# A change to a kernel

A Trainium2 kernel in raw Bass. Each change is traced through the code before it is run; then its result is given, and at the end why.

## The inputs

The reference program's inputs, by name, type and shape:

~~~text
x: float32 [6250, 128]
src: int32 [106250]
dst: int32 [106250]
edge_type_4: int32 [106250]
edge_weight: float32 [106250]
L0_gnn_W: float32 [128, 128]
L0_gnn_b: float32 [128]
L1_gnn_W1: float32 [4, 256, 128]
L1_gnn_b1: float32 [4, 128]
L1_gnn_W2: float32 [4, 128, 128]
L1_gnn_b2: float32 [4, 128]
L1_gnn_W_ih: float32 [384, 128]
L1_gnn_W_hh: float32 [384, 128]
L1_gnn_b_ih: float32 [384]
L1_gnn_b_hh: float32 [384]
~~~

## The kernel

This version passes the check below. Parts that the changes do not touch are left out, as marked.

~~~python
from contextlib import ExitStack
import numpy as np
import concourse.bass as bass
from concourse import mybir
from concourse.alu_op_type import AluOpType as ALU
F32 = mybir.dt.float32
BF16 = mybir.dt.bfloat16
I32 = mybir.dt.int32
ACT = mybir.ActivationFunctionType
AX = mybir.AxisListType.X
P = 128
WIN = 32
GT = 4
PR = 2
GP = GT // PR
NG = 4
UT = GT * NG
CW = 125
LAG = 4
FAR = 1.0e6
EPS = 1e-5
def gnn_program(nc, x, src, dst, etype, eweight, W0, b0, W1, b1, W2, b2, Wih, Whh, bih, bhh, out,
                force_general=False):
    N, D = x.shape
    E = src.shape[0]
    T = W1.shape[0]
    KEYS = WIN * T
    NCH = N // CW
    NTILE = -(-E // P)
    NB = -(-NTILE // UT)
    NT = NB * UT
    NBLK = 4
    PB = NT // PR // NBLK
    NCOL = NT + UT
    NW = -(-N // WIN)
# ... lines 36 to 41 stand in the diff
    p_tab = nc.dram_tensor("p_tab", [N, T * D], F32).ap()
    q_tab = nc.dram_tensor("q_tab", [NPAD, T * D], F32).ap()
    h_tab = nc.dram_tensor("h_tab", [NCH * P, CW], F32).ap()
    c_tab = nc.dram_tensor("c_tab", [NCH * T, CW], F32).ap()
    base_tab = nc.dram_tensor("base_tab", [NT // PR], I32).ap()
    p_rows = p_tab.rearrange("n (t d) -> (n t) d", t=T)
    q_rows = q_tab.rearrange("n (t d) -> (n t) d", t=T)
    with ExitStack() as ctx:
        def sb(name, shape, dt=F32):
            return ctx.enter_context(nc.sbuf_tensor(name, shape, dt))
        def sem(name):
            return ctx.enter_context(nc.semaphore(name))
        xs = sb("xs", [P, NCH, D])
        accs = sb("accs", [P, NPAD * T])
        acc0 = accs[:, 0:NPAD]
        cnt = accs[0:T, NPAD:2 * NPAD]
        A0 = 2 * NPAD
        def tmp(n, dt=F32):
# ... lines 60 to 68 stand in the diff
        w_t = sb("w_t", [P, NCOL])
        src_t = sb("src_t", [P, NCOL], I32)
        src4_t = sb("src4_t", [P, NCOL], I32)
        base_row = sb("base_row", [1, NT // PR], I32)
        base_f = sb("base_f", [PB, NBLK])
# ... lines 74 to 80 stand in the diff
        ones = sb("ones", [P, P])
        iota = sb("iota", [P, KEYS])
        w0t = sb("w0t", [P, D])
        w1a = sb("w1a", [P, T, D])
        w1b = sb("w1b", [P, T, D])
        w2 = sb("w2", [P, T, D])
        b2s = sb("b2s", [T, D])
        wih = sb("wih", [P, 3, D])
        whh = sb("whh", [P, 3, D])
        brow = sb("brow", [1, (1 + T) * D])
        b0r = sb("b0r", [P, D])
        b1r = sb("b1r", [P, T * D])
        bg_raw = sb("bg_raw", [6, D])
        bg = sb("bg", [P, 6])
        brz = sb("brz", [P, 2])
        G = sb("G", [P, NG, GT, D])
        rowno = sb("rowno", [P, 2, UT], I32)
        hot = sb("hot", [P, NG, GT, KEYS])
        hotT = sb("hotT", [P, 2, GT * P])
        rows = sb("rows", [P, 2, GT, D])
        qwin = sb("qwin", [P, NG, GP, D])
# ... lines 102 to 117 stand in the diff
        stf = st[:, :, :].rearrange("p a b -> p (a b)")
        gru = stf[:, 0:5 * CW].rearrange("p (a b) -> p a b", a=5)
# ... lines 120 to 129 stand in the diff
        class Steps:
            def __init__(self, key, names, ahead=1):
                self.sem, self.names, self.m, self.ahead = s[key], names.split(), len(names.split()), ahead
            def start(self, eng):
                eng.sem_inc(self.sem, self.ahead * self.m)
            def at(self, name, c, back=0):
                return c * self.m + ((self.ahead - back) * self.m + self.names.index(name) + 1)
            def wait(self, eng, name, c, back=0):
# ... lines 138 to 152 stand in the diff
        n_pair_last = E // (PR * P) - (NBLK - 1) * PB
        n_tail = E % (PR * P)
        assert 0 < n_tail and n_pair_last == PB - 1
        def bcast(ap, n):
# ... lines 157 to 180 stand in the diff
            eng.wait_ge(s["baseout"], 16)
            eng.dma_start(base_row[:, :], base_tab.rearrange("(a n) -> a n", a=1)).then_inc(s["basein"], 16)
            eng.wait_ge(s["qpad"], 1)
            half = (NPAD - N) // 2
            eng.dma_start(q_tab[N:N + half, :], zrows[0:half, :]).then_inc(s["mid_st"], 16)
            eng.dma_start(q_tab[N + half:NPAD, :], zrows[0:NPAD - N - half, :]).then_inc(s["upd_st"], 16)
        def act_prologue(eng):
            eng.wait_ge(s["const"], 5)
            def ld(to, ap):
                eng.dma_start(to, ap).then_inc(s["wload"], 16)
            ld(w_raw[:, 0, :], W0)
            ld(w_raw[:, 1:4, :], Wih.rearrange("(k p) d -> p k d", k=3))
            ld(w_raw[:, 4:7, :], Whh.rearrange("(k p) d -> p k d", k=3))
            ld(brow[:, 0:D], b0.rearrange("(a d) -> a d", a=1))
            ld(brow[:, D:], b1.rearrange("(a t) d -> a (t d)", a=1))
            ld(bg_raw[0:3, :], bih.rearrange("(k d) -> k d", k=3))
            ld(bg_raw[3:6, :], bhh.rearrange("(k d) -> k d", k=3))
            ld(w1a[:, :, :], W1[:, 0:D, :].rearrange("t f g -> f t g"))
# ... lines 199 to 204 stand in the diff
            eng.activation(whh[:, :, :].rearrange("p k d -> p (k d)"), pb[1][:, 0:3 * D], ACT.Copy)
            eng.activation(bg[:, :], pb[1][:, 384:390], ACT.Copy)
            eng.activation(b1r[:, :], pb[3][:, :], ACT.Copy)
            eng.activation(b0r[:, :], pb[2][:, 0:D], ACT.Copy).then_inc(s["sets"], 1)
        def act_edges(eng):
            for n, to in enumerate((src_t, rel_t, typ_t, w_t, src4_t, key_t)):
                eng.wait_ge(s["preT"], n + 1)
                b = 4 + 2 * (n % 2)
                half = NT // 2
                for k in range(2):
                    ins = eng.activation(
                        to[:, k * half:(k + 1) * half].rearrange("e (g p r) -> e g r p", g=NBLK // 2, r=PR),
                        pb[b + k][:, 0:half].rearrange("e (g r p) -> e g r p", g=NBLK // 2, r=PR), ACT.Copy)
                ins.then_inc(s["preC"], 1)
            eng.wait_ge(s["preC"], 6)
            eng.activation(src_t[:, NT:], src_t[:, 0:UT], ACT.Copy)
# ... lines 221 to 227 stand in the diff
                eng.transpose(pb[1][:, k * D:(k + 1) * D], w_raw[:, 4 + k, :], ident[:, :])
            eng.transpose(pb[1][:, 384:390], bg_raw[:, :], ident[0:6, 0:6])
# ... lines 230 to 239 stand in the diff
                b = 4 + 2 * (n % 2)
                for k in range(NBLK * PR):
                    c = k * PB % (NT // 2)
                    ins = eng.transpose(pb[b + 2 * k // (NBLK * PR)][:, c:c + PB],
                                        a[:, k // PR, k % PR * P:(k % PR + 1) * P], ident[0:PB, 0:PB])
                ins.then_inc(s["preT"], 1)
        def pool_prologue(eng):
            L = NBLK - 1
            eng.memset(dst_i[:, L, :], int(FAR)).then_inc(s["pads"], 1)
            eng.memset(src_i[:, L, :], 0).then_inc(s["pads"], 1)
            eng.memset(typ_i[:, L, :], 0).then_inc(s["pads"], 1)
            eng.memset(w_a[:, L, :], 0.0).then_inc(s["pads"], 1)
            eng.memset(ones[:, :], 1.0).then_inc(s["const"], 1)
            eng.wait_ge(s["const"], 1)
            eng.affine_select(out=ident[:, :], in_=ones[:, :], compare_op=ALU.is_equal, fill=0.0, base=0,
                              pattern=[[-1, P]], channel_multiplier=1).then_inc(s["const"], 1)
            eng.iota(iota[:, :], [[1, KEYS]], base=0, channel_multiplier=0,
                     allow_small_or_imprecise_dtypes=True).then_inc(s["const"], 1)
            eng.iota(tile_no[:, :], [[PR * PB, NBLK]], base=0, channel_multiplier=PR,
                     allow_small_or_imprecise_dtypes=True).then_inc(s["const"], 1)
# ... lines 260 to 418 stand in the diff
                    step(j, n, q, w, NG - q if last else NG)
                    if c is not None:
                        chunk(c, j * (UT // PR), q)
            def alone(c, pairs):
                for k in range(NG):
                    chunk(c, pairs, k)
            if general:
                with eng.Fori(0, NW) as w:
                    if sweep_start:
                        sweep_start(w * NB, w)
                    with eng.Fori(0, NB - 1) as j:
                        body(j, w * NB + j, w)
                    body(NB - 1, w * NB + (NB - 1), w, last=True)
                    if sweep_end:
                        sweep_end(w)
                with eng.Fori(0, NCH) as c:
# ... lines 435 to 445 left out
        class Group:
            def __init__(self, j, n, q, ahead=0):
# ... lines 448 to 452 left out
                turn = 1 if q + ahead < NG else 2
# ... lines 454 to 457 left out
        def pairs_in(eng, key, g, back=0, p=0):
            eng.wait_ge(s[key], g.pair + (RING * GP - back * GP + p))
        def bases(eng, j, w, first=0, many=UT // PR):
            if w is not None:
                return [w * WIN] * many
            _, v = nc.values_load_multi_w_load_instructions(
                base_row[0:1, bass.ds(j * (UT // PR) + first, many)], engines=[eng.engine], min_val=0, max_val=LASTB,
                skip_runtime_bounds_check_because="they were clamped to this range")
            return v
        def first_rownos(eng, layer_no, table, ev):
            eng.tensor_copy(rowno[:, layer_no, :], table[:, 0:UT]).then_inc(s[ev], NG)
        def next_rownos(eng, layer_no, table, ev, g):
            eng.tensor_copy(rowno[:, layer_no, g.slot * GT:(g.slot + 1) * GT],
                            table[:, bass.ds(g.col + UT, GT)]).then_inc(s[ev], 1)
        def sums_in(eng, key, pairs):
            eng.wait_ge(s[key], pairs + RING * GP)
        def l0_pool(eng, general):
            def sweep_end(w):
                eng.wait_ge(s["out0"], (w + 1) * (NB * NG) + RING)
                apart(eng)
                for k in s_g0:
                    eng.dma_reset(range(k.num, k.num + 1))
# ... lines 480 to 486 stand in the diff
                apart(eng)
                for t in range(GT):
                    k = g.slot * GT + t
                    eng.indirect_dma_start(G[:, g.slot, t, :], None, t0_tab,
                                           bass.IndirectOffsetOnAxis(rowno[:, 0, k:k + 1], 0)).then_inc(s_g0[g.slot], 16)
            layer(eng, general, step, lambda c, pairs, k: None, sweep_end=sweep_end)
        def l0_dve(eng, general):
            eng.sem_inc(s["hot0"], RING)
            eng.sem_inc(s["acc0"], RING * GP)
# ... lines 496 to 504 stand in the diff
                eng.tensor_tensor(typehot[:, g.slot], mid(iota[:, 0:T], GT), bcast(typ_t[:, cols], T), ALU.is_equal)
                eng.tensor_tensor(nodehot[:, g.slot], mid(iota[:, 0:WIN], GT), bcast(rel_t[:, cols], WIN),
                                  ALU.is_equal).then_inc(s["dv0"], 1)
                eng.wait_ge(s["dv0"], g.gi + 1)
                eng.tensor_tensor(nodew[:, g.slot], nodehot[:, g.slot], bcast(w_t[:, cols], WIN),
                                  ALU.mult).then_inc(s["hot0"], 1)
            AHEAD = 2
            base = {}
            def step(j, n, q, w, left):
# ... lines 514 to 518 left out
                eng.wait_ge(*grp("out0", g))
                next_rownos(eng, 0, src_t, "idx0", g)
                o = pb[g.two]
                for p in range(GP):
# ... lines 523 to 525 left out
                    eng.tensor_tensor(a, o[:, p * WIN:(p + 1) * WIN], a, ALU.add)
                    a = cnt[:, bass.ds(b, WIN)]
                    eng.tensor_tensor(a, o[0:T, 256 + p * WIN:256 + (p + 1) * WIN], a, ALU.add).then_inc(s["acc0"], 1)
# ... lines 529 to 531 left out
            def sweep_end(w):
                eng.wait_ge(s["hot0"], (w + 1) * (NB * NG) + RING)
                eng.tensor_scalar(rel_t[:, :], rel_t[:, :], float(-WIN), None, ALU.add).then_inc(s["shift"], 1)
                eng.wait_ge(s["shift"], w + 1)
            def chunk(c, pairs, k):
                xc = xs[0:CW, bass.ds(c, 1), :].rearrange("p a d -> p (a d)")
                if k == 0:
                    MP.wait(eng, "sumsT", c)
                    MA.wait(eng, "x1", c, 1)
                    MD.done(eng.tensor_tensor(x1s, pb[6][0:CW, 0:D], xc, ALU.add))
# ... lines 542 to 548 stand in the diff
            layer(eng, general, step, chunk, sweep_start, sweep_end)
            MA.wait(eng, "cnt", NCH - 1)
            MD.wait(eng, "q", NCH - 1)
            eng.memset(accs[:, 0:A0], 0.0).then_inc(s["zeroed"], 1)
        def l0_act(eng, general):
            MA.start(eng)
            def chunk(c, pairs, k):
                cols = bass.ds(c * CW, CW)
                if k == 0:
                    sums_in(eng, "acc0", pairs)
                    eng.wait_ge(s["mid_st"], c * 64 + 16)
                    MP.wait(eng, "sumsT", c, 1)
                    MA.done(eng.activation(st[:, 0, 0:CW], acc0[:, cols], ACT.Copy))
                    MA.done(eng.activation(g_cnt[:, :], cnt[:, cols], ACT.Copy))
# ... lines 563 to 569 stand in the diff
                if k == 2:
                    MP.wait(eng, "pq", c)
                    MA.done(eng.activation(st[0:CW, 1, :], pb[7][0:CW, :], ACT.Copy))
            layer(eng, general, lambda *a: None, chunk)
        def l0_pe(eng, general):
            eng.sem_inc(s["out0"], RING)
            MP.start(eng)
            eng.wait_ge(s["t0_done"], 2 * NH + 2)
            def step(j, n, q, w, left):
                g = Group(j, n, q)
                eng.wait_ge(*grp("hot0", g))
                eng.wait_ge(s_g0[g.slot], g.gathered)
                pairs_in(eng, "acc0", g, back=1)
                o = pb[g.two]
# ... lines 584 to 587 left out
                for t in range(GT):
                    p = t // PR
                    ins = eng.matmul(o[0:T, 256 + p * WIN:256 + (p + 1) * WIN], typehot[:, g.slot, t, :],
                                     nodehot[:, g.slot, t, :], start=t % PR == 0, stop=t % PR == PR - 1)
                ins.then_inc(s["out0"], 1)
            def sweep_end(w):
                eng.wait_ge(s["swept0"], w + 1)
            def chunk(c, pairs, k):
                if k == 0:
                    MA.wait(eng, "sums", c)
                    MD.wait(eng, "x1", c, 1)
                    MP.done(eng.transpose(pb[6][0:CW, 0:D], st[:, 0, 0:CW], ident[:, :]))
                if k == 1:
                    MD.wait(eng, "h", c)
                    MA.wait(eng, "hT", c, 1)
                    MP.done(eng.transpose(pb[6][:, 256:256 + CW], st[0:CW, 0, P:2 * P], ident[0:CW, 0:CW]))
                if k == 2:
                    MA.wait(eng, "hT", c)
                    MA.wait(eng, "p", c, 1)
                    MD.wait(eng, "q", c, 1)
# ... lines 608 to 611 left out
        def l0_sp(eng, general):
            def store(to, ap):
                eng.dma_start(to, ap).then_inc(s["mid_st"], 16)
            def chunk(c, pairs, k):
                if k == 0:
                    MA.wait(eng, "cnt", c)
                    store(c_tab[bass.ds(c * T, T), :], g_cnt[:, :])
                if k == 1:
                    MA.wait(eng, "hT", c)
                    store(h_tab[bass.ds(c * P, P), :], h1s[:, :])
                if k == 2:
                    MA.wait(eng, "p", c)
                    store(p_tab[bass.ds(c * CW, CW), :], st[0:CW, 1, :])
                    MD.wait(eng, "q", c)
# ... lines 626 to 628 left out
        def l1_pool(eng, general):
            def sweep_end(w):
                eng.wait_ge(s["out1"], (w + 1) * (NB * NG) + RING)
# ... lines 632 to 635 left out
                eng.sem_inc(s["swept1"], 1)
            eng.wait_ge(s["mid_st"], MID_STORED)
            R = (NW if general else 1) * NB * NG
            eng.wait_ge(s["out0"], R + RING)
            def step(j, n, q, w, left):
                g = Group(j, n, q)
                eng.wait_ge(s["idx1"], g.gi + 1)
                eng.wait_ge(*grp("sum1", g, NG))
                apart(eng)
                for t in range(GT):
                    k = g.slot * GT + t
                    eng.indirect_dma_start(G[:, g.slot, t, :], None, p_rows,
                                           bass.IndirectOffsetOnAxis(rowno[:, 1, k:k + 1], 0)).then_inc(s_g1[g.slot], 16)
            layer(eng, general, step, lambda c, pairs, k: None, sweep_end=sweep_end)
        def l1_sp(eng, general):
            eng.wait_ge(s["mid_st"], MID_STORED)
            eng.wait_ge(s["upd_st"], 16)
            def chunk(c, pairs, k):
                if k == 0:
                    UD.wait(eng, "diff", c, 1)
                    eng.dma_start(h1s[:, :], h_tab[bass.ds(c * P, P), :]).then_inc(s["upd_ld"], 16)
                    eng.dma_start(g_cnt[:, :], c_tab[bass.ds(c * T, T), :]).then_inc(s["upd_ld"], 16)
                if k == NG - 1:
                    UD.wait(eng, "out", c)
                    eng.dma_start(out[bass.ds(c * CW, CW), :], o_st[0:CW, :]).then_inc(s["upd_st"], 16)
# ... lines 661 to 664 left out
            def windows(g, first):
                eng.wait_ge(*grp("exp1", g, NG))
                for p in range(GP):
                    b = base["v"][(g.slot - first) * GP + p]
                    eng.dma_start(qwin[:, g.slot, p, :], q_rows[bass.ds(b * T, KEYS), :]).then_inc(s_q[g.slot], 16)
            def step(j, n, q, w, left):
# ... lines 671 to 681 left out
            eng.wait_ge(s["upd_st"], 16 * NCH + 16)
        def l1_dve(eng, general):
            eng.sem_inc(s["hot1"], RING)
            eng.sem_inc(s["sum1"], RING)
            eng.sem_inc(s["acc1"], RING * GP)
            UD.start(eng)
            first_rownos(eng, 1, src4_t, "idx1")
            eng.wait_ge(s["zeroed"], 2)
            def hots(g):
                eng.wait_ge(*grp("out1", g, NG))
                eng.tensor_tensor(hot[:, g.slot], mid(iota[:, :], GT), bcast(key_t[:, bass.ds(g.col, GT)], KEYS),
                                  ALU.is_equal).then_inc(s["hot1"], 1)
            def total(g):
                eng.wait_ge(*grp("exp1", g))
                eng.wait_ge(s_g1[g.slot], g.gathered)
                eng.wait_ge(*grp("out1", g, 2))
                eng.tensor_tensor(rows[:, g.two], pb[2 + g.two][:, :].rearrange("p (t d) -> p t d", d=D), G[:, g.slot],
                                  ALU.add).then_inc(s["sum1"], 1)
                next_rownos(eng, 1, src4_t, "idx1", g)
            base = {}
            def step(j, n, q, w, left):
# ... lines 703 to 709 left out
                eng.wait_ge(*grp("out1", g))
                for p in range(GP):
                    pairs_in(eng, "acc1", g, p=p)
                    a = accs[:, bass.ds(base["v"][q * GP + p] * T, KEYS)]
                    eng.tensor_tensor(a, pb[4 + g.two][:, p * KEYS:(p + 1) * KEYS], a, ALU.add).then_inc(s["acc1"], 1)
# ... lines 715 to 718 left out
            def sweep_end(w):
                eng.wait_ge(s["hot1"], (w + 1) * (NB * NG) + RING)
                eng.tensor_scalar(key_t[:, :], key_t[:, :], float(-KEYS), None, ALU.add).then_inc(s["shift"], 1)
                eng.wait_ge(s["shift"], w + (1 + NW))
                eng.wait_ge(s["swept1"], w + 1)
# ... lines 724 to 742 left out
        def l1_act(eng, general):
            eng.sem_inc(s["tc1"], RING)
            eng.sem_inc(s["relu1"], RING)
            UA.start(eng)
            eng.activation(tiny[:, 1:2], tiny[:, 0:1], ACT.Sigmoid)
            def hot_copy(g):
                eng.wait_ge(*grp("tr1", g))
                eng.wait_ge(*grp("exp1", g, 2))
                eng.activation(hotT[:, g.two, :], pb[g.two][:, :], ACT.Copy).then_inc(s["tc1"], 1)
            def relu(g):
                eng.wait_ge(*grp("sum1", g))
                eng.activation(rows[:, g.two], rows[:, g.two], ACT.Relu).then_inc(s["relu1"], 1)
            def step(j, n, q, w, left):
# ... lines 756 to 778 left out
        def l1_pe(eng, general):
            for k in ("tr1", "exp1", "out1"):
                eng.sem_inc(s[k], RING)
# ... lines 782 to 784 left out
            MD.wait(eng, "q", NCH - 1)
            MA.wait(eng, "p", NCH - 1)
            def turn(g):
                eng.wait_ge(*grp("hot1", g))
                eng.wait_ge(*grp("tc1", g, 2))
                for t in range(GT):
                    ins = eng.transpose(pb[g.two][:, t * P:(t + 1) * P], hot[:, g.slot, t, :], ident[:, :])
                ins.then_inc(s["tr1"], 1)
            def expand(g):
                eng.wait_ge(*grp("tc1", g))
                eng.wait_ge(s_q[g.slot], g.loaded)
                eng.wait_ge(*grp("sum1", g, 2))
                for t in range(GT):
                    ins = eng.matmul(pb[2 + g.two][:, t * D:(t + 1) * D], hotT[:, g.two, t * P:(t + 1) * P],
                                     qwin[:, g.slot, t // PR, :], start=True, stop=True)
                ins.then_inc(s["exp1"], 1)
            def sums(g):
                eng.wait_ge(*grp("relu1", g))
                pairs_in(eng, "acc1", g, back=1)
                for t in range(GT):
                    p = t // PR
                    ins = eng.matmul(pb[4 + g.two][:, p * KEYS:(p + 1) * KEYS], rows[:, g.two, t, :], hot[:, g.slot, t, :],
                                     start=t % PR == 0, stop=t % PR == PR - 1)
                ins.then_inc(s["out1"], 1)
            def step(j, n, q, w, left):
# ... lines 810 to 843 left out
        def choose(eng, programs):
            eng.wait_ge(s["prep"], 1)
            flag = nc.values_load(flag_i[0:1, 0:1], engines=[eng.engine], min_val=0, max_val=1)
# ... lines 847 to 859 left out
        def _(eng):
            act_prologue(eng)
            act_edges(eng)
            first_act(eng)
            choose(eng, [l0_act, l1_act])
        @block.tensor
        def _(eng):
            pe_prologue(eng)
            pe_edges(eng)
            first_pe(eng)
# ... lines 870 to 876 stand in the diff
        @block.gpsimd
        def _(eng):
            pool_prologue(eng)
            pool_edges(eng)
            choose(eng, [l0_pool, l1_pool])
_INS = ["x", "src", "dst", "edge_type_4", "edge_weight", "L0_gnn_W", "L0_gnn_b", "L1_gnn_W1", "L1_gnn_b1", "L1_gnn_W2",
        "L1_gnn_b2", "L1_gnn_W_ih", "L1_gnn_W_hh", "L1_gnn_b_ih", "L1_gnn_b_hh"]
# ... lines 884 to 896 left out
~~~

## The check

Each version is built for the chip and then run in the instruction-level simulator with its race detector on. The run must end, and the outputs must be finite and agree with the reference within bounds. A version can fail by a data race, a semaphore race, a deadlock, NaN or inf, wrong values, a read of memory that it has not written, or a refusal by the build. The simulator fills memory that was never written with NaN and refuses most reads of bytes that still belong to an earlier tile.

## Change 1, to the kernel above

~~~diff
--- before.py
+++ after.py
@@ -36,6 +36,7 @@
     NPAD = NW * WIN
     LASTB = NPAD - WIN
     PCH = 5
+    NH = NCH // (2 * PCH)
     assert NBLK * PB * PR == NT and PB <= P
     assert D == P and KEYS == P and NCH * CW == N and CW <= P and NCH % (2 * PCH) == 0
     t0_tab = nc.dram_tensor("t0_tab", [N, D], F32).ap()
@@ -60,9 +61,9 @@
             t = accs[0:PB, A0 + n * ECOL:A0 + (n + 1) * ECOL]
             return (t if dt == F32 else t.bitcast(dt)).rearrange("p (g e) -> p g e", g=NBLK)
         ECOL = NBLK * PR * P
-        assert A0 + 11 * ECOL <= NPAD * T
+        assert A0 + 10 * ECOL <= NPAD * T
         dst_i, src_i, typ_i = tmp(0, I32), tmp(1, I32), tmp(2, I32)
-        w_a, dst_a, src_a, typ_a, rel_a, key_a, src4_a, bad_a = (tmp(n) for n in range(3, 11))
+        w_a, src_a, typ_a, rel_a, key_a, src4_a, cap_a = (tmp(n) for n in range(3, 10))
         rel_t = sb("rel_t", [P, NCOL])
         key_t = sb("key_t", [P, NCOL])
         typ_t = sb("typ_t", [P, NCOL])
@@ -74,7 +75,10 @@
         base_i = sb("base_i", [PB, NBLK], I32)
         tile_no = sb("tile_no", [PB, NBLK])
         late = sb("late", [PB, NBLK])
-        badp = sb("badp", [P, 4])
+        top = sb("top", [PB, NBLK])
+        low = sb("low", [PB, NBLK])
+        bad = sb("bad", [PB, 3, NBLK])
+        badp = sb("badp", [P, 2])
         tiny = sb("tiny", [P, 2])
         flag_i = sb("flag_i", [1, 1], I32)
         ident = sb("ident", [P, P])
@@ -102,16 +106,19 @@
         nodehot = sb("nodehot", [P, NG, GT, WIN], BF16)
         nodew = sb("nodew", [P, NG, GT, WIN])
         typehot = sb("typehot", [P, NG, GT, T], BF16)
-        stats = sb("stats", [P, 2 * PCH, 6])
-        mv = sb("mv", [P, 2 * PCH, 2])
-        sd = sb("sd", [P, 2 * PCH])
-        rs = sb("rs", [P, 2 * PCH])
+        stats = sb("stats", [P, 1, 6])
+        mv = sb("mv", [P, 2])
+        sd = sb("sd", [P, 1])
+        rs = sb("rs", [P, 1])
         st = sb("st", [P, 3, T * D])
         h1s = sb("h1s", [P, CW])
         x1s = st[0:CW, 0, 2 * P:3 * P]
         h0t = st[:, :, :].rearrange("p a b -> p (a b)")[:, 0:2 * PCH * P].rearrange("p (a b) -> p a b", a=2)
         w_raw = qwin[:, :, :, :].rearrange("p a b d -> p (a b) d")[:, 0:7, :]
         zrows = rows[:, 0, :, :].rearrange("p t d -> p (t d)")
+        xstats = rows[0:CW, 1, :, :].rearrange("p t d -> p (t d)")[:, 0:NCH * 6].rearrange("p (c k) -> p c k", k=6)
+        shift0, var0, sd0, rs0 = (rows[0:CW, 1, :, :].rearrange("p t d -> p (t d)")[:, (6 + i) * NCH:(7 + i) * NCH]
+                                  for i in range(4))
         h0 = hot[:, :, :, :].rearrange("p a b k -> p (a b k)")
         t0s = G[:, :, :, :].rearrange("p a b k -> p (a b k)")
         g_cnt = sb("g_cnt", [T, CW])
@@ -120,10 +127,10 @@
         o_st = stf[:, 2 * T * D:2 * T * D + D]
         pb = [ctx.enter_context(nc.psum_tensor(f"bank{i}", [P, 512], F32)) for i in range(8)]
         s = {n: sem("s_" + n) for n in (
-            "x0 x1 edges pads const wload wT rows_in sets prep scan flagsum flag preT preC baseout basein fload qpad "
-            "ln_d ln_a ln_p t0_store0 t0_store1 last_t0 zeroed "
-            "t0_done t0_free xcopy dv dv0 wrap idx0 idx1 swept0 swept1 zero hot0 out0 acc0 hot1 tr1 tc1 exp1 sum1 relu1 out1 acc1 shift "
+            "dst_in edges pads const wload wT step sets prep scan flagsum stats0 preT preC baseout basein qpad "
+            "sqrt0 norm0 tr0 copy0 mm0 t0_done t0_store0 t0_store1 zeroed dv0 wrap idx0 idx1 swept0 swept1 zero hot0 out0 acc0 hot1 tr1 tc1 exp1 sum1 relu1 out1 acc1 shift "
             "mid_d mid_a mid_p mid_st upd_d upd_a upd_p upd_ld upd_st").split()}
+        s_x = [sem(f"s_x{i}") for i in range(NH)]
         s_g0 = [sem(f"s_gather0_{q}") for q in range(NG)]
         s_g1 = [sem(f"s_gather1_{q}") for q in range(NG)]
         s_q = [sem(f"s_qwin{q}") for q in range(NG)]
@@ -138,15 +145,12 @@
                 eng.wait_ge(self.sem, self.at(name, c, back))
             def done(self, ins):
                 ins.then_inc(self.sem, 1)
-        MD = Steps("mid_d", "x1 stats mean eps inv newton half rstd two h q")
+        MD = Steps("mid_d", "x1 stats mean eps inv twice half rstd h q")
         MA = Steps("mid_a", "sums cnt x1 sqrt hT p")
         MP = Steps("mid_p", "sumsT hT pq")
         UD = Steps("upd_d", "rh pre diff zdiff new out")
         UA = Steps("upd_a", "agg r z n")
         UP = Steps("upd_p", "agg gates outT")
-        LD = Steps("ln_d", "stats mean eps inv newton half rstd two h")
-        LA = Steps("ln_a", "sqrt hT")
-        LP = Steps("ln_p", "hT t0", 2)
         RING = 4
         def apart(eng):
             eng.nop(nofuse=True)
@@ -157,24 +161,29 @@
             return ap.unsqueeze(2).to_broadcast([ap.shape[0], ap.shape[1], n])
         def mid(ap, n):
             return ap.unsqueeze(1).to_broadcast([ap.shape[0], n, ap.shape[1]])
-        def load_edges(eng, ap, to):
+        def load_edges(eng, ap, to, pads, ev):
             W = PR * P
             cut = (NBLK - 1) * PB * W
-            eng.dma_start(to[:, 0:NBLK - 1, :], ap[0:cut].rearrange("(g p e) -> p g e", p=PB, e=W)).then_inc(s["edges"], 16)
-            eng.wait_ge(s["pads"], 4)
+            eng.dma_start(to[:, 0:NBLK - 1, :], ap[0:cut].rearrange("(g p e) -> p g e", p=PB, e=W)).then_inc(s[ev], 16)
+            eng.wait_ge(s["pads"], pads)
             eng.dma_start(to[0:n_pair_last, NBLK - 1, :],
-                          ap[cut:cut + n_pair_last * W].rearrange("(p e) -> p e", e=W)).then_inc(s["edges"], 16)
+                          ap[cut:cut + n_pair_last * W].rearrange("(p e) -> p e", e=W)).then_inc(s[ev], 16)
             eng.dma_start(to[n_pair_last:PB, NBLK - 1, 0:n_tail],
-                          ap[E - n_tail:E].rearrange("(a e) -> a e", a=1)).then_inc(s["edges"], 16)
-        EDGES_IN = 4 * 3 * 16
-        WLOADS = 12 * 16
+                          ap[E - n_tail:E].rearrange("(a e) -> a e", a=1)).then_inc(s[ev], 16)
+        DST_IN = 3 * 16
+        EDGES_IN = 3 * 3 * 16
+        WLOADS = 11 * 16
         def sp_prologue(eng):
-            for ap, to in ((dst, dst_i), (src, src_i), (etype, typ_i), (eweight, w_a)):
-                load_edges(eng, ap, to)
-            half = NCH // 2
-            for i, k in enumerate(("x0", "x1")):
-                eng.dma_start(xs[0:CW, i * half:(i + 1) * half, :],
-                              x[i * half * CW:(i + 1) * half * CW, :].rearrange("(c p) d -> p c d", p=CW)).then_inc(s[k], 16)
+            def load_x(i):
+                m = 2 * PCH
+                eng.dma_start(xs[0:CW, i * m:(i + 1) * m, :],
+                              x[i * m * CW:(i + 1) * m * CW, :].rearrange("(c p) d -> p c d", p=CW)).then_inc(s_x[i], 16)
+            load_edges(eng, dst, dst_i, 1, "dst_in")
+            load_x(0)
+            for n, (ap, to) in enumerate(((src, src_i), (etype, typ_i), (eweight, w_a))):
+                load_edges(eng, ap, to, n + 2, "edges")
+            for i in range(1, NH):
+                load_x(i)
             eng.wait_ge(s["prep"], 4)
             with nc.allow_non_contiguous_dma(reason="one small transposition of the bases"):
                 eng.dma_start(base_tab.rearrange("(g p) -> p g", p=PB), base_i[:, :]).then_inc(s["baseout"], 16)
@@ -199,6 +208,7 @@
             ld(w1b[:, :, :], W1[:, D:2 * D, :].rearrange("t f g -> f t g"))
             ld(w2[:, :, :], W2.rearrange("t f g -> f t g"))
             ld(b2s[:, :], b2)
+            eng.activation(tiny[:, 1:2], tiny[:, 0:1], ACT.Sqrt)
             eng.wait_ge(s["wT"], 1)
             eng.activation(w0t[:, :], pb[0][:, 0:D], ACT.Copy)
             eng.activation(wih[:, :, :].rearrange("p k d -> p (k d)"), pb[0][:, D:4 * D], ACT.Copy)
@@ -221,7 +231,9 @@
             eng.activation(src4_t[:, NT:], src4_t[:, 0:UT], ACT.Copy).then_inc(s["wrap"], 1)
         def pe_prologue(eng):
             eng.wait_ge(s["const"], 3)
-            eng.wait_ge(s["wload"], 11 * 16)
+            eng.wait_ge(s["scan"], 1)
+            eng.matmul(pb[2][:, 256:257], ones[0:PB, :], badp[0:PB, 0:1], start=True, stop=True).then_inc(s["flagsum"], 1)
+            eng.wait_ge(s["wload"], WLOADS)
             for k in range(4):
                 eng.transpose(pb[0][:, k * D:(k + 1) * D], w_raw[:, k, :], ident[:, :])
             for k in range(3):
@@ -230,10 +242,7 @@
             eng.matmul(pb[2][:, 0:D], ones[0:1, :], brow[:, 0:D], start=True, stop=True)
             eng.matmul(pb[3][:, :], ones[0:1, :], brow[:, D:], start=True, stop=True).then_inc(s["wT"], 1)
         def pe_edges(eng):
-            eng.wait_ge(s["scan"], 1)
-            eng.wait_ge(s["sets"], 1)
-            eng.matmul(pb[3][:, 0:1], ones[0:PB, :], badp[0:PB, 3:4], start=True, stop=True).then_inc(s["flagsum"], 1)
-            eng.wait_ge(s["prep"], 5)
+            eng.wait_ge(s["prep"], 6)
             for n, a in enumerate((src_a, rel_a, typ_a, w_a, src4_a, key_a)):
                 if n >= 2:
                     eng.wait_ge(s["preC"], n - 1)
@@ -260,159 +269,165 @@
             eng.memset(tiny[:, 0:1], 1.0).then_inc(s["const"], 1)
             eng.memset(zrows, 0.0).then_inc(s["qpad"], 1)
         def pool_edges(eng):
-            eng.wait_ge(s["edges"], EDGES_IN)
-            eng.tensor_copy(typ_a, typ_i).then_inc(s["dv"], 1)
-            eng.tensor_copy(src_a, src_i).then_inc(s["dv"], 1)
-            eng.tensor_copy(dst_a, dst_i).then_inc(s["dv"], 1)
-            eng.wait_ge(s["dv"], 2)
-            eng.tensor_scalar(src4_a, src_a, float(T), None, ALU.mult).then_inc(s["dv"], 1)
-            eng.wait_ge(s["dv"], 4)
-            eng.tensor_tensor(src4_a, src4_a, typ_a, ALU.add).then_inc(s["dv"], 1)
-            eng.memset(h0, 0.0).then_inc(s["zero"], 1)
             eng.memset(accs[:, 0:A0], 0.0).then_inc(s["zero"], 1)
-        def dve_edges(eng):
+            eng.wait_ge(s["preT"], 6)
+            eng.memset(accs[:, A0:], 0.0).then_inc(s["zeroed"], 1)
+        in_order = [0]
+        def seq(eng, ins):
+            in_order[0] += 1
+            ins.then_inc(s["step"], 1)
+            eng.wait_ge(s["step"], in_order[0])
+        def dve_scan(eng):
             eng.wait_ge(s["const"], 4)
-            eng.wait_ge(s["dv"], 5)
-            p = [0]
-            def seq(ins):
-                p[0] += 1
-                ins.then_inc(s["rows_in"], 1)
-                eng.wait_ge(s["rows_in"], p[0])
-            seq(eng.tensor_scalar(base_f[:, :], dst_a[:, :, 0], float(LASTB), None, ALU.min))
-            seq(eng.tensor_tensor(rel_a, dst_a, bcast(base_f[:, :], PR * P), ALU.subtract))
-            seq(eng.tensor_scalar(bad_a, rel_a, float(WIN) - 0.5, None, ALU.is_gt))
-            seq(eng.scalar_tensor_tensor(bad_a, rel_a, FAR / 2, bad_a, ALU.is_lt, ALU.mult))
-            seq(eng.tensor_reduce(badp[0:PB, 0:1], bad_a, mybir.AxisListType.XY, ALU.max))
-            seq(eng.tensor_scalar(bad_a, rel_a, -0.5, None, ALU.is_lt))
-            seq(eng.tensor_reduce(badp[0:PB, 1:2], bad_a, mybir.AxisListType.XY, ALU.max))
-            seq(eng.tensor_scalar(late[:, :], tile_no[:, :], CW / UT, -float(CW * (LAG - 1)) + 0.25, ALU.mult, ALU.add))
-            seq(eng.tensor_scalar(late[:, :], late[:, :], float(LASTB), None, ALU.min))
-            seq(eng.tensor_tensor(late[:, :], base_f[:, :], late[:, :], ALU.is_lt))
-            seq(eng.tensor_reduce(badp[0:PB, 2:3], late[:, :], AX, ALU.max))
-            seq(eng.tensor_reduce(badp[0:PB, 3:4], badp[0:PB, 0:3], AX, ALU.max))
+            eng.wait_ge(s["dst_in"], DST_IN)
+            eng.tensor_scalar(cap_a, dst_i, float(N - 1), None, ALU.min)
+            eng.tensor_reduce(low[:, :], dst_i, AX, ALU.min)
+            eng.tensor_scalar(late[:, :], tile_no[:, :], CW / UT, -float(CW * (LAG - 1)) + 0.25, ALU.mult, ALU.add)
+            seq(eng, eng.tensor_scalar(base_f[:, :], dst_i[:, :, 0], float(LASTB), None, ALU.min))
+            eng.tensor_reduce(top[:, :], cap_a, AX, ALU.max)
+            seq(eng, eng.tensor_scalar(late[:, :], late[:, :], float(LASTB), None, ALU.min))
+            eng.tensor_tensor(bad[:, 0, :], base_f[:, :], late[:, :], ALU.is_lt)
+            eng.tensor_tensor(bad[:, 1, :], low[:, :], base_f[:, :], ALU.is_lt)
+            seq(eng, eng.tensor_tensor(top[:, :], top[:, :], base_f[:, :], ALU.subtract))
+            seq(eng, eng.tensor_scalar(bad[:, 2, :], top[:, :], float(WIN) - 0.5, None, ALU.is_gt))
             if force_general:
-                seq(eng.tensor_scalar(badp[0:PB, 3:4], badp[0:PB, 3:4], 1.0, None, ALU.add))
-            eng.sem_inc(s["scan"], 1)
+                seq(eng, eng.tensor_scalar(bad[:, 2, :], bad[:, 2, :], 1.0, None, ALU.add))
+            eng.tensor_reduce(badp[0:PB, 0:1], bad[:, :, :], mybir.AxisListType.XY, ALU.max).then_inc(s["scan"], 1)
+        def dve_flag(eng):
             eng.wait_ge(s["flagsum"], 1)
-            seq(eng.tensor_scalar(badp[:, 0:1], pb[3][:, 0:1], 0.5, None, ALU.is_gt))
+            seq(eng, eng.tensor_scalar(badp[:, 0:1], pb[2][:, 256:257], 0.5, None, ALU.is_gt))
             eng.tensor_copy(flag_i[:, :], badp[0:1, 0:1]).then_inc(s["prep"], 1)
             eng.tensor_scalar(badp[:, 1:2], badp[:, 0:1], -1.0, 1.0, ALU.mult, ALU.add).then_inc(s["prep"], 1)
             eng.wait_ge(s["prep"], 2)
             eng.tensor_scalar(base_f[:, :], base_f[:, :], badp[0:PB, 1:2], None, ALU.mult).then_inc(s["prep"], 1)
             eng.wait_ge(s["prep"], 3)
             eng.tensor_copy(base_i[:, :], base_f[:, :]).then_inc(s["prep"], 1)
-            seq(eng.tensor_tensor(rel_a, dst_a, bcast(base_f[:, :], PR * P), ALU.subtract))
+        def dve_edges(eng):
+            eng.wait_ge(s["edges"], EDGES_IN)
+            eng.tensor_copy(src_a, src_i)
+            eng.tensor_copy(typ_a, typ_i)
+            seq(eng, eng.tensor_tensor(rel_a, dst_i, bcast(base_f[:, :], PR * P), ALU.subtract))
+            eng.scalar_tensor_tensor(src4_a, src_a, float(T), typ_a, ALU.mult, ALU.add).then_inc(s["prep"], 1)
             eng.scalar_tensor_tensor(key_a, rel_a, float(T), typ_a, ALU.mult, ALU.add).then_inc(s["prep"], 1)
             eng.wait_ge(s["sets"], 1)
-            eng.tensor_tensor(brz[:, :], bg[:, 0:2], bg[:, 3:5], ALU.add).then_inc(s["sets"], 1)
-        def ln_dve(eng, S, A, c, m, o, get, put):
-            for i in range(m):
-                if i == 0:
-                    apart(eng)
-                ins = eng.bn_stats(stats[0:CW, o + i, :], get(i))
-            S.done(ins)
+            eng.tensor_tensor(brz[:, :], bg[:, 0:2], bg[:, 3:5], ALU.add)
+        def ln_dve(eng, S, A, c, src_rows, to):
+            var, sq, r = mv[0:CW, 1:2], sd[0:CW, :], rs[0:CW, :]
+            apart(eng)
+            S.done(eng.bn_stats(stats[0:CW, 0, :], src_rows))
             S.wait(eng, "stats", c)
             apart(eng)
-            for i in range(m):
-                ins = eng.bn_aggr(mv[0:CW, o + i, :], stats[0:CW, o + i, :])
-            S.done(ins)
+            S.done(eng.bn_aggr(mv[0:CW, :], stats[0:CW, 0, :]))
             S.wait(eng, "mean", c)
-            var, sq, r = mv[0:CW, o:o + m, 1], sd[0:CW, o:o + m], rs[0:CW, o:o + m]
             S.done(eng.tensor_scalar(var, var, EPS, None, ALU.add))
             A.wait(eng, "sqrt", c)
             S.done(eng.reciprocal(r, sq))
             S.wait(eng, "inv", c)
-            S.done(eng.tensor_tensor(r, r, var, ALU.mult))
-            S.wait(eng, "newton", c)
-            S.done(eng.tensor_tensor(sq, r, sq, ALU.add))
+            S.done(eng.scalar_tensor_tensor(sq, r, var, sq, ALU.mult, ALU.add))
+            S.wait(eng, "twice", c)
+            S.done(eng.reciprocal(r, sq))
             S.wait(eng, "half", c)
-            S.done(eng.reciprocal(r, sq))
+            S.done(eng.tensor_scalar(r, r, 2.0, None, ALU.mult))
             S.wait(eng, "rstd", c)
-            S.done(eng.tensor_scalar(r, r, 2.0, None, ALU.mult))
-            S.wait(eng, "two", c)
-            for i in range(m):
-                ins = eng.tensor_scalar(put(i), get(i), mv[0:CW, o + i, 0:1], rs[0:CW, o + i:o + i + 1],
-                                        ALU.subtract, ALU.mult)
-            S.done(ins)
-        def ln_act(eng, S, D_, c, m, o):
+            S.done(eng.tensor_scalar(to, src_rows, mv[0:CW, 0:1], r, ALU.subtract, ALU.mult))
+        def ln_act(eng, S, D_, c):
             D_.wait(eng, "eps", c)
-            S.done(eng.activation(sd[0:CW, o:o + m], mv[0:CW, o:o + m, 1], ACT.Sqrt))
-        NH = NCH // (2 * PCH)
+            S.done(eng.activation(sd[0:CW, :], mv[0:CW, 1:2], ACT.Sqrt))
         HALF = PCH * P
-        def halves(eng, f):
+        def nodes(ap, m=PCH):
+            return ap.rearrange("p (i n) -> p i n", n=P)[:, 0:m, 0:CW]
+        def dve_stats(eng):
+            for c in range(NCH):
+                if c % (2 * PCH) == 0:
+                    eng.wait_ge(s_x[c // (2 * PCH)], 16)
+                ins = eng.bn_stats(xstats[:, c, :], xs[0:CW, c, :])
+            seq(eng, ins)
+            mean_e, m2_e, mean_o, m2_o = (xstats[:, :, i] for i in (1, 2, 4, 5))
+            eng.tensor_tensor(shift0, mean_e, mean_o, ALU.add)
+            eng.tensor_tensor(var0, m2_e, m2_o, ALU.add)
+            seq(eng, eng.tensor_tensor(rs0, mean_e, mean_o, ALU.subtract))
+            seq(eng, eng.scalar_tensor_tensor(rs0, rs0, 0.25, rs0, ALU.mult, ALU.mult))
+            seq(eng, eng.scalar_tensor_tensor(var0, var0, 1.0 / D, rs0, ALU.mult, ALU.add))
+            eng.tensor_scalar(var0, var0, EPS, None, ALU.add).then_inc(s["stats0"], 1)
+            eng.wait_ge(s["sqrt0"], 1)
+            seq(eng, eng.reciprocal(rs0, sd0))
+            seq(eng, eng.tensor_tensor(rs0, rs0, var0, ALU.mult))
+            seq(eng, eng.tensor_tensor(sd0, rs0, sd0, ALU.add))
+            seq(eng, eng.reciprocal(rs0, sd0))
+            eng.scalar_tensor_tensor(shift0, shift0, -1.0, rs0, ALU.mult, ALU.mult).then_inc(s["stats0"], 1)
+            eng.tensor_scalar(sd0, rs0, 2.0, None, ALU.mult).then_inc(s["stats0"], 1)
+        def lagged(eng, first, second):
+            first(0, 0)
+            with eng.Fori(0, NH - 1) as j:
+                first(j, 1)
+                second(j, 0)
+                first(j + 1, 0)
+                second(j, 1)
+            first(NH - 1, 1)
+            second(NH - 1, 0)
+            second(NH - 1, 1)
+        def first_act(eng):
+            eng.wait_ge(s["stats0"], 1)
+            eng.activation(sd0, var0, ACT.Sqrt).then_inc(s["sqrt0"], 1)
+            eng.wait_ge(s["stats0"], 3)
             with eng.Fori(0, NH) as j:
-                f(j)
-        def first_dve(eng):
-            LD.start(eng)
-            eng.sem_inc(s["t0_done"], 2)
-            def body(j):
                 for a in range(2):
                     c = j * 2 + a
-                    hc = lambda i: h0[0:CW, a * HALF + i * P:a * HALF + (i + 1) * P]
-                    eng.wait_ge(s["xcopy"], c + 1)
-                    ln_dve(eng, LD, LA, c, PCH, a * PCH, hc, hc)
-                for a in range(2):
-                    c = j * 2 + a
-                    LP.wait(eng, "t0", c)
-                    eng.wait_ge(s["t0_free"], c + 1)
-                    q = t0s[:, a * HALF:(a + 1) * HALF].rearrange("p (i d) -> p i d", d=D)
-                    eng.tensor_tensor(q[:, 0:4, :], pb[4 + 2 * a][:, :].rearrange("p (i d) -> p i d", d=D),
-                                      mid(b0r[:, :], 4), ALU.add)
-                    eng.tensor_tensor(q[:, 4, :], pb[5 + 2 * a][:, 0:D], b0r[:, :], ALU.add).then_inc(s["t0_done"], 1)
-            halves(eng, body)
-        def first_act(eng):
-            LA.start(eng)
-            eng.activation(tiny[:, 1:2], tiny[:, 0:1], ACT.Sqrt)
-            eng.wait_ge(s["x0"], 16)
-            eng.wait_ge(s["x1"], 16)
-            eng.wait_ge(s["zero"], 1)
-            def body(j):
-                for a in range(2):
-                    c = j * 2 + a
-                    LP.wait(eng, "hT", c, 2)
-                    eng.activation(h0[0:CW, a * HALF:(a + 1) * HALF],
-                                   xs[0:CW, bass.ds(c * PCH, PCH), :].rearrange("p c d -> p (c d)"),
-                                   ACT.Copy).then_inc(s["xcopy"], 1)
-                for a in range(2):
-                    c = j * 2 + a
-                    ln_act(eng, LA, LD, c, PCH, a * PCH)
-                    LP.wait(eng, "hT", c)
-                    LP.wait(eng, "t0", c, 2)
-                    eng.activation(h0t[:, a, 0:512], pb[2 * a][:, :], ACT.Relu)
-                    LA.done(eng.activation(h0t[:, a, 512:HALF], pb[2 * a + 1][:, 0:HALF - 512], ACT.Relu))
-            halves(eng, body)
+                    eng.wait_ge(s["tr0"], c + 1)
+                    for i in range(PCH):
+                        k = bass.ds(c * PCH + i, 1)
+                        ins = eng.activation(h0[0:CW, a * HALF + i * P:a * HALF + (i + 1) * P],
+                                             xs[0:CW, k, :].rearrange("p c d -> p (c d)"), ACT.Relu,
+                                             bias=shift0[:, k], scale=sd0[:, k])
+                    ins.then_inc(s["norm0"], 1)
         def first_pe(eng):
-            LP.start(eng)
+            eng.sem_inc(s["tr0"], 2)
+            eng.sem_inc(s["mm0"], 2)
             eng.wait_ge(s["sets"], 1)
             eng.wait_ge(s["preC"], 6)
-            def body(j):
-                for a in range(2):
-                    c = j * 2 + a
-                    LD.wait(eng, "h", c)
-                    LA.wait(eng, "hT", c, 1)
-                    for i in range(PCH):
-                        ins = eng.transpose(pb[2 * a + i // 4][:, (i % 4) * P:(i % 4 + 1) * P],
-                                            h0[:, a * HALF + i * P:a * HALF + (i + 1) * P], ident[:, :])
-                    LP.done(ins)
-                    LA.wait(eng, "hT", c)
-                    eng.wait_ge(s["t0_done"], c + 1)
-                    for i in range(PCH):
-                        ins = eng.matmul(pb[4 + 2 * a + i // 4][:, (i % 4) * P:(i % 4 + 1) * P],
-                                         h0t[:, a, i * P:(i + 1) * P], w0t[:, :], start=True, stop=True)
-                    LP.done(ins)
-            halves(eng, body)
+            def turn(j, a):
+                c = j * 2 + a
+                eng.wait_ge(s["norm0"], c + 1)
+                eng.wait_ge(s["copy0"], c + 1)
+                for i in range(PCH):
+                    ins = eng.transpose(pb[2 * a + i // 4][:, (i % 4) * P:(i % 4) * P + CW],
+                                        h0[0:CW, a * HALF + i * P:a * HALF + (i + 1) * P], ident[0:CW, 0:CW])
+                ins.then_inc(s["tr0"], 1)
+            def product(j, a):
+                c = j * 2 + a
+                eng.wait_ge(s["copy0"], c + 3)
+                eng.wait_ge(s["t0_done"], c + 1)
+                for i in range(PCH):
+                    ins = eng.matmul(pb[4 + 2 * a + i // 4][0:CW, (i % 4) * P:(i % 4 + 1) * P],
+                                     h0t[:, a, i * P:i * P + CW], w0t[:, :], start=True, stop=True)
+                ins.then_inc(s["mm0"], 1)
+            lagged(eng, turn, product)
+        def first_dve(eng):
+            eng.sem_inc(s["copy0"], 2)
+            eng.sem_inc(s["t0_done"], 2)
+            def copy(j, a):
+                c = j * 2 + a
+                eng.wait_ge(s["tr0"], c + 3)
+                eng.wait_ge(s["mm0"], c + 1)
+                eng.tensor_copy(nodes(h0t[:, a, 0:512], 4), nodes(pb[2 * a][:, :], 4))
+                eng.tensor_copy(h0t[:, a, 512:512 + CW], pb[2 * a + 1][:, 0:CW]).then_inc(s["copy0"], 1)
+            def add_b0(j, a):
+                eng.wait_ge(s["mm0"], j * 2 + (a + 3))
+                eng.wait_ge(s["t0_store%d" % a], j * 16 + 16)
+                q = t0s[0:CW, a * HALF:(a + 1) * HALF].rearrange("p (i d) -> p i d", d=D)
+                eng.tensor_tensor(q[:, 0:4, :], pb[4 + 2 * a][0:CW, :].rearrange("p (i d) -> p i d", d=D),
+                                  mid(b0r[0:CW, :], 4), ALU.add)
+                eng.tensor_tensor(q[:, 4, :], pb[5 + 2 * a][0:CW, 0:D], b0r[0:CW, :], ALU.add).then_inc(s["t0_done"], 1)
+            lagged(eng, copy, add_b0)
         def first_sp(eng):
-            eng.sem_inc(s["t0_free"], 2)
-            def body(j):
+            for a in range(2):
+                eng.sem_inc(s["t0_store%d" % a], 16)
+            with eng.Fori(0, NH) as j:
                 for a in range(2):
                     eng.wait_ge(s["t0_done"], j * 2 + (a + 3))
                     eng.dma_start(t0_tab[bass.ds((j * 2 + a) * (PCH * CW), PCH * CW), :].rearrange("(i p) d -> p i d", p=CW),
                                   t0s[0:CW, a * HALF:(a + 1) * HALF].rearrange("p (i d) -> p i d", d=D)
                                   ).then_inc(s["t0_store%d" % a], 16)
-                for a in range(2):
-                    eng.wait_ge(s["t0_store%d" % a], j * 16 + 16)
-                    eng.sem_inc(s["t0_free"], 1)
-            halves(eng, body)
         def layer(eng, general, step, chunk, sweep_start=None, sweep_end=None):
             def body(j, n, w, last=False, c=None):
                 for q in range(NG):
@@ -480,7 +495,7 @@
                     eng.sem_clear(k)
                 eng.sem_inc(s["swept0"], 1)
             for a in range(2):
-                eng.wait_ge(s["t0_store%d" % a], NH * 16)
+                eng.wait_ge(s["t0_store%d" % a], NH * 16 + 16)
             def step(j, n, q, w, left):
                 g = Group(j, n, q)
                 eng.wait_ge(s["idx0"], g.gi + 1)
@@ -496,9 +511,7 @@
             MD.start(eng)
             eng.wait_ge(s["wrap"], 1)
             first_rownos(eng, 0, src_t, "idx0")
-            eng.wait_ge(s["zero"], 2)
-            eng.wait_ge(s["preT"], 6)
-            eng.memset(accs[:, A0:], 0.0).then_inc(s["zeroed"], 1)
+            eng.wait_ge(s["zero"], 1)
             def hots(g):
                 cols = bass.ds(g.col, GT)
                 eng.wait_ge(*grp("out0", g, NG))
@@ -542,7 +555,7 @@
                     MD.wait(eng, "x1", c)
                 if k == 1:
                     MP.wait(eng, "hT", c, 1)
-                    ln_dve(eng, MD, MA, c, 1, 0, lambda i: x1s, lambda i: st[0:CW, 0, P:2 * P])
+                    ln_dve(eng, MD, MA, c, x1s, st[0:CW, 0, P:2 * P])
                 if k == 2:
                     MP.wait(eng, "pq", c)
                     MD.done(eng.tensor_tensor(st[0:CW, 2, :], pb[5][0:CW, :], b1r[0:CW, :], ALU.add))
@@ -563,7 +576,7 @@
                 if k == 1:
                     MD.wait(eng, "x1", c)
                     MA.done(eng.activation(xs[0:CW, bass.ds(c, 1), :].rearrange("p a d -> p (a d)"), x1s, ACT.Copy))
-                    ln_act(eng, MA, MD, c, 1, 0)
+                    ln_act(eng, MA, MD, c)
                     MP.wait(eng, "hT", c)
                     MP.wait(eng, "pq", c, 1)
                     MA.done(eng.activation(h1s[:, :], pb[6][:, 256:256 + CW], ACT.Relu))
@@ -870,7 +883,10 @@
             choose(eng, [l0_pe, l1_pe])
         @block.vector
         def _(eng):
+            dve_scan(eng)
+            dve_flag(eng)
             dve_edges(eng)
+            dve_stats(eng)
             first_dve(eng)
             eng.wait_ge(s["basein"], 16)
             choose(eng, [l0_dve, l1_dve])
~~~

### Trace

1. The diff, hunk by hunk.
- `NH` moves up.
- Temporaries: `dst_a` and `bad_a` go, `cap_a` = `tmp(9)` comes.
- New SBUF tensors `top`, `low`, `bad`; `badp` shrinks to 2 columns.
- `stats`, `mv`, `sd`, `rs` shrink. `xstats`, `shift0`, `var0`, `sd0`, `rs0` alias `rows[:, 1]`.
- The semaphore list is renamed and `s_x[i]` is added.
- `MD` drops from 11 names to 10; `LD`, `LA`, `LP` go.
- `load_edges` takes its own pad count and semaphore; `DST_IN` = 48, `EDGES_IN` = 144, `WLOADS` = 176; x arrives in NH pieces.
- The Sqrt on `tiny` moves into `act_prologue`.
- The flag matmul moves to `pe_prologue`, from `pb[3][:, 0:1]` to `pb[2][:, 256:257]`; `pe_edges` waits for `prep` 6.
- `pool_edges` is now two memsets. The edge preparation is `dve_scan`, `dve_flag`, `dve_edges`. `ln_dve` is for a single chunk; `dve_stats` and a new first layer are added.
- `l0_pool` waits for `NH * 16 + 16`; `l0_dve` waits for `zero` 1 and loses its memset.

2. Counts. `dst` posts 3 × 16 = 48 on `dst_in`; three arrays post 144 on `edges`. The `ld` calls number 7 + 1 + 3 = 11, giving 176, equal to the old `11 * 16`. The pad memsets run dst, src, typ, w and the waits are 1, 2, 3, 4, which match. `prep` receives four increments in `dve_flag` and two in `dve_edges`, total 6. `const` receives ones 1, ident 2, iota 3, `tile_no` 4, `tiny` 5, so the moved Sqrt stands behind `wait_ge(s["const"], 5)`. `zeroed` gets one from `pool_edges` and one from `l0_dve`, meeting the wait for 2. `MD` calls x1, stats, mean, eps, inv, twice, half, rstd, h, q: ten for ten names.

3. Do the flag result and the `b0` broadcast collide in bank 2? TensorE writes `pb[2][:, 256:257]` and increments `flagsum`. It then waits only on `wload` 176, runs eight transposes into banks 0 and 1, and issues `eng.matmul(pb[2][:, 0:D], ones[0:1, :], brow[:, 0:D], start=True, stop=True)`. VectorE, after `wait_ge(s["flagsum"], 1)`, reads `pb[2][:, 256:257]` on all 128 partitions. Between `flagsum` and the second matmul TensorE waits on nothing that VectorE posts: `prep` is first awaited in `pe_edges`, later. VectorE in turn does not wait on `wT` before its read. The two accesses to bank 2 are therefore unordered in both directions, over all four quadrants.

4. Do disjoint columns, 256 against 0 to 127, save it? The Trainium skill, page "PSUM — Partial Sum Buffer", states that a different address in the same bank and quadrant still collides and that guarding must be by bank. The value survives, since `start=True` clears bits and not data, but the overlap remains. ScalarE's read `eng.activation(b0r[:, :], pb[2][:, 0:D], ACT.Copy)` waits only on `wT`, so it is also unordered against VectorE's read, and read against read collides by the same page. The old code placed the matmul behind `eng.wait_ge(s["sets"], 1)`, and the next TensorE work waited on `prep` 5, after the flag read. Both guards are gone for this bank. This is a bank conflict that no line closes. In time the weights may land late, but timing is not an order.

5. Same-engine reads on VectorE without their own semaphore. In `dve_scan`, `cap_a`, `low` and `late` are written without an increment, then `seq` waits on the fourth instruction. Readers `top` and `late` come after that wait. The Trainium skill, page "VectorE: DVE Perf Modes", says a same-engine read-after-write needs a semaphore or an intervening operation; every pair here has the wait on a later instruction of the in-order queue between writer and reader. `bad[:, 0]` and `bad[:, 1]` are read two `seq` waits later. `top - base_f` follows the second `seq`. Closed.

6. `dve_stats`. The writes of `shift0` and `var0` precede a `seq`. `var0 += EPS` posts `stats0` 1; ScalarE writes `sd0` and posts `sqrt0`; VectorE waits for it. At the tail, `shift0` and `sd0` read `rs0` after the last `seq`, and the write of `sd0` follows the reciprocal that read it. Values: r = 1/(var/s + s) is half the reciprocal deviation, `shift0` = −(mean_e + mean_o)·r = −mean·rstd, and scale = 2r. The variance is (m2_e + m2_o)/128 + (difference)²/4, correct if fields 1, 2, 4, 5 hold each half's mean and summed squares about that mean; the Trainium skill does not say. The alias needs 10·NCH ≤ 512 words of `rows[:, 1]`, apart from `zrows` in `rows[:, 0]`.

7. First-layer pipeline, with `tr0`, `mm0`, `copy0`, `t0_done` pre-raised by 2. Order: first(0), first(1), second(0), first(2), second(1), and so on. `turn(0)` needs `norm0` 1 and `copy0` 1; `copy(0)` needs `tr0` 3, that is `turn(0)`. `product(0)` needs `copy0` 3. `turn(2)` needs `copy0` 3, which frees banks 0 and 1. `copy(2)` needs `mm0` 3, which frees `h0t[:, 0]`, and TensorE has issued `product(0)` before `turn(2)`. `add_b0(0)` needs `mm0` 3 and `t0_store0` 16. `product(2)` needs `t0_done` 3, freeing banks 4 and 5. ScalarE at c = 2 waits `tr0` 3 before rewriting `h0` half 0. The last trip has c = 2·NH − 1 and `t0_done` ends at 2·NH + 2, the value `l0_pe` awaits. Stores end at 16·NH + 16. No cycle appears.

8. Pre-increments from a different engine than the first waiter: ScalarE's wait for `tr0` 1 is met by the single `sem_inc` of 2, and the next increment depends on `norm0`, so one increment alone can meet it. `t0_store` 16 is met by the SP increment, and the first store depends on `t0_done` 3, which follows that wait.

9. Removed items. The `h0` memset goes, and reads now cover `h0[0:CW]` only; the PSUM copies take `0:CW` columns. `b0r` reaches `add_b0` behind `sets` 1 in `dve_edges`. `brz` lost its increment, yet later `t0_done` posts from the same queue reach the other engines; its reader is among the lines left out. The memset of `accs[:, A0:]` waits `preT` 6; TensorE's transposes follow `prep` 6, after VectorE's last reads of the temporaries. `pe_edges` no longer waits on `sets`, but writes banks 4 to 7 only. `turn` writes bank 2 after `norm0`, long after the flag read. The write of `badp[:, 0:1]` follows `flagsum`.

10. Weighing. Counts, aliases and the first-layer pipeline close. The open fault is bank 2: VectorE's read of `pb[2][:, 256:257]` has no order against TensorE's write of `pb[2][:, 0:D]` or ScalarE's read of it, on every schedule, and it comes in the prologue. A detector that went by bytes only would let it through. The forecast is a data race reported as a PSUM bank conflict.

Verdict before the run: it fails with a data race (chance of passing: 30 in 100).

### Result

The version failed with a data race.

~~~text
PsumBankConflict: PSUM bank conflict (core 0): PE WRITE(bank2) and the earlier DVE READ(bank2) both use PSUM bank 2, partitions 0-31, and nothing orders them: the earlier instruction is DVE instruction #12 and engine PE is only synchronized with DVE instructions through #11.
Prior Instruction I-3046 : DVE TensorScalarPtr wait:S[s_flagsum]>=1 out=[dt.float32@badp_set:[[2, 128], [1, 1]]] in=[dt.float32@bank2_set+256:[[512, 128], [1, 1]], 0.5] op0=AluOpType.is_gt reverse0=False op1=AluOpType.bypass reverse1=False apply_transpose=False is_tensor_scalar_addr=False is_scalar_tensor_tensor=False is_tensor_tensor_scan=False negate_second_output=False  update:S[s_step]++1
Current Instruction I-1610 :  PE Matmult out=[dt.float32@bank2_set:[[512, 128], [1, 128]]] in=[dt.float32@brow_set:[[640, 1], [1, 128]], dt.float32@ones_set:[[128, 1], [1, 128]]] start_tensor_calc=True stop_tensor_calc=True tile_size=(32, 128) tile_position=(0, 0) 
~~~

## Trying a fix

Step 3 found it: DVE #12 is the `is_gt` read, while PE's `b0` matmul knows DVE only through #11. The flag needs a bank nobody reuses before that read. Bank 4 qualifies: its next writer, `pe_edges`, already waits for `prep` 6.

~~~diff
--- before.py
+++ after.py
@@ -233,5 +233,5 @@
             eng.wait_ge(s["const"], 3)
             eng.wait_ge(s["scan"], 1)
-            eng.matmul(pb[2][:, 256:257], ones[0:PB, :], badp[0:PB, 0:1], start=True, stop=True).then_inc(s["flagsum"], 1)
+            eng.matmul(pb[4][:, 256:257], ones[0:PB, :], badp[0:PB, 0:1], start=True, stop=True).then_inc(s["flagsum"], 1)
             eng.wait_ge(s["wload"], WLOADS)
             for k in range(4):
@@ -296,5 +296,5 @@
         def dve_flag(eng):
             eng.wait_ge(s["flagsum"], 1)
-            seq(eng, eng.tensor_scalar(badp[:, 0:1], pb[2][:, 256:257], 0.5, None, ALU.is_gt))
+            seq(eng, eng.tensor_scalar(badp[:, 0:1], pb[4][:, 256:257], 0.5, None, ALU.is_gt))
             eng.tensor_copy(flag_i[:, :], badp[0:1, 0:1]).then_inc(s["prep"], 1)
             eng.tensor_scalar(badp[:, 1:2], badp[:, 0:1], -1.0, 1.0, ALU.mult, ALU.add).then_inc(s["prep"], 1)
~~~

The prologue uses banks 0 to 3 for weights, so bank 4 holds only the flag until VectorE has posted `prep` 6, after its read. ScalarE reads bank 4 only behind `preT`, so its pairing with the flag read closes too. No count or space changes, and no wait is added. The remaining risk is a second fault hidden by the first, perhaps in the new first layer or at a left-out reader of `brz`; the printed orders look closed. Chance of passing: 83 in 100.

The patched version passed the check.

The run confirms the cause: with the flag in bank 4 the conflict is gone and no second fault shows; it was not run on a chip. The patch cures the fault. It adds no wait and gives up no part of the change: TensorE still issues the flag sum before its wait for the weight loads. Another cure would be a wait for `prep` 1 before the `b0` matmul, which would make that matmul wait for the flag read.

## Why change 1 failed

The rule that decides the case stands in the Trainium skill, page "PSUM — Partial Sum Buffer": two engines on one bank and quadrant need an order even at disjoint columns. That page says a chip raises `PSUM_COLLISION` and readers can get wrong data when the accesses overlap in time. Before the change, the flag matmul stood behind `eng.wait_ge(s["sets"], 1)`, and TensorE's next work waited on `prep` 5, after the flag read.

The trace in hindsight. Step 3 decided it and step 4 supplied the bank rule. The result settles step 10's doubt: for two engines in PSUM the detector goes by bank and quadrant, not by bytes. The pass of the patched version, which differs only in the flag's bank, bears out in the simulator, within the check's bounds, the `bn_stats` field layout assumed in step 6 and the alias bound 10·NCH ≤ 512. It also shows no fault at the reader of `brz` that step 9 noted as left out. The ScalarE pair of step 4 was not reported; in the patched version the `b0r` read stays in bank 2 and the flag read is in bank 4, so that pair no longer shares a bank, and ScalarE reads bank 4 only behind `preT`.

To carry over. When a matmul result moves to spare columns of a PSUM bank already in use, list the accesses to the same bank and quadrants, and for each pair on two engines, with the new matmul's write and with the read of its result, find the wait that orders the two; disjoint columns give no protection, while disjoint quadrants do.
